# Scan phase: ordering between the ScalarE copies into the hi buffer and the GpSimd residual subtracts where one scan direction hands over to the next

A Trainium2 kernel in raw Bass, reviewed for correctness before it was run.

## The reference

~~~python
import numpy as np
import jax
import jax.numpy as jnp
def _softmax(x, axis=-1):
    return jax.nn.softmax(x, axis=axis)
def _gelu(x):
    return jax.nn.gelu(x, approximate=True)
def _silu(x):
    return jax.nn.silu(x)
def _sigmoid(x):
    return jax.nn.sigmoid(x)
def _layernorm(x, axis=-1, eps=1e-5):
    m = jnp.mean(x, axis=axis, keepdims=True)
    v = jnp.var(x, axis=axis, keepdims=True)
    return (x - m) / jnp.sqrt(v + eps)
def _scatter_add(tgt, idx, src, axis=0):
    return tgt.at[idx].add(src)
def _segment_sum(src, seg, n):
    return jax.ops.segment_sum(src, seg, n)
kernel_name = 'mk_conv_preact_d2_conv_nchw48_2c24cf'
def setup_inputs(seed: int = 0):
    np.random.seed(seed)
    _w = jnp.asarray
    def _rec_inputs():
        import jax
        import jax.numpy as jnp
        _gk = jax.random.key(seed)
        x = -0.0002221 + 1 * jax.random.normal(jax.random.fold_in(_gk, 1), (2, 48, 512, 512), jnp.float32)
        return x
    x = _rec_inputs()
    def _L0_conv_setup():
        import jax, jax.numpy as jnp
        import numpy as np
        from jax import lax
        DIM = 48
        HEADS = 8
        NBLK = 4
        DN = ('NCHW', 'OIHW', 'NCHW')
        EPS = 1e-12
        def _to_blocks(t, b, heads, c, h1, w1, N):
            t = t.reshape(b, heads, c, h1, N, w1, N)
            t = t.transpose(0, 1, 2, 4, 6, 3, 5)
            return t.reshape(b, heads, c * N * N, h1 * w1)
        def _from_blocks(t, b, heads, c, h1, w1, N):
            t = t.reshape(b, heads, c, N, N, h1, w1)
            t = t.transpose(0, 1, 2, 5, 3, 6, 4)
            return t.reshape(b, heads * c, h1 * N, w1 * N)
        key = jax.random.key(seed)
        ks = jax.random.split(key, 5)
        return {'x': jax.random.normal(ks[0], (2, DIM, 512, 512), dtype=jnp.float32), 'qkv_w': jax.random.normal(ks[1], (3 * DIM, DIM, 1, 1), dtype=jnp.float32) * 0.05, 'dw_w': jax.random.normal(ks[2], (3 * DIM, 1, 3, 3), dtype=jnp.float32) * 0.05, 'proj_w': jax.random.normal(ks[3], (DIM, DIM, 1, 1), dtype=jnp.float32) * 0.05, 'temperature': jnp.ones((HEADS, 1, 1), dtype=jnp.float32)}
    _L0_conv_all = _L0_conv_setup()
    _L0_conv_in = {k: v for k, v in _L0_conv_all.items() if k in ('qkv_w', 'dw_w', 'proj_w', 'temperature', )}
    del _L0_conv_all
    def _L1_conv_setup():
        import jax, jax.numpy as jnp
        import numpy as np
        B, C, H, W = (32, 48, 64, 128)
        K = 5
        def _conv1d(x, w, b):
            y = jax.lax.conv_general_dilated(x, w, window_strides=(1,), padding=[(2, 2)], dimension_numbers=('NCH', 'OIH', 'NCH'))
            return y + b[None, :, None]
        key = jax.random.key(seed)
        ks = jax.random.split(key, 7)
        s = 0.02
        return {'x': jax.random.normal(ks[0], (B, C, H, W), dtype=jnp.float32), 'down_w': jax.random.normal(ks[1], (C, C, K), dtype=jnp.float32) * s, 'down_b': jax.random.normal(ks[2], (C,), dtype=jnp.float32) * s, 'right_w': jax.random.normal(ks[3], (C, C, K), dtype=jnp.float32) * s, 'right_b': jax.random.normal(ks[4], (C,), dtype=jnp.float32) * s, 'left_w': jax.random.normal(ks[5], (C, C, K), dtype=jnp.float32) * s, 'left_b': jax.random.normal(ks[6], (C,), dtype=jnp.float32) * s}
    _L1_conv_all = _L1_conv_setup()
    _L1_conv_in = {k: v for k, v in _L1_conv_all.items() if k in ('down_w', 'down_b', 'right_w', 'right_b', 'left_w', 'left_b', )}
    del _L1_conv_all
    return {
        "x": x,
        "L0_conv_qkv_w": _L0_conv_in["qkv_w"],
        "L0_conv_dw_w": _L0_conv_in["dw_w"],
        "L0_conv_proj_w": _L0_conv_in["proj_w"],
        "L0_conv_temperature": _L0_conv_in["temperature"],
        "L1_conv_down_w": _L1_conv_in["down_w"],
        "L1_conv_down_b": _L1_conv_in["down_b"],
        "L1_conv_right_w": _L1_conv_in["right_w"],
        "L1_conv_right_b": _L1_conv_in["right_b"],
        "L1_conv_left_w": _L1_conv_in["left_w"],
        "L1_conv_left_b": _L1_conv_in["left_b"],
    }
def reference(x, L0_conv_qkv_w, L0_conv_dw_w, L0_conv_proj_w, L0_conv_temperature, L1_conv_down_w, L1_conv_down_b, L1_conv_right_w, L1_conv_right_b, L1_conv_left_w, L1_conv_left_b):
    import jax
    import jax.numpy as jnp
    def _L0_conv_ref(x, qkv_w, dw_w, proj_w, temperature):
        import jax, jax.numpy as jnp
        import numpy as np
        from jax import lax
        DIM = 48
        HEADS = 8
        NBLK = 4
        DN = ('NCHW', 'OIHW', 'NCHW')
        EPS = 1e-12
        def _to_blocks(t, b, heads, c, h1, w1, N):
            t = t.reshape(b, heads, c, h1, N, w1, N)
            t = t.transpose(0, 1, 2, 4, 6, 3, 5)
            return t.reshape(b, heads, c * N * N, h1 * w1)
        def _from_blocks(t, b, heads, c, h1, w1, N):
            t = t.reshape(b, heads, c, N, N, h1, w1)
            t = t.transpose(0, 1, 2, 5, 3, 6, 4)
            return t.reshape(b, heads * c, h1 * N, w1 * N)
        b, _, h, w = x.shape
        N = NBLK
        h_pad = -h % N
        w_pad = -w % N
        if h_pad or w_pad:
            x = jnp.pad(x, ((0, 0), (0, 0), (0, h_pad), (0, w_pad)), mode='reflect')
        h_after, w_after = (h + h_pad, w + w_pad)
        h1, w1 = (h_after // N, w_after // N)
        qkv = lax.conv_general_dilated(x, qkv_w, (1, 1), 'VALID', dimension_numbers=DN)
        qkv = lax.conv_general_dilated(qkv, dw_w, (1, 1), ((1, 1), (1, 1)), dimension_numbers=DN, feature_group_count=3 * DIM)
        q, k, v = jnp.split(qkv, 3, axis=1)
        c = DIM // HEADS
        q = _to_blocks(q, b, HEADS, c, h1, w1, N)
        k = _to_blocks(k, b, HEADS, c, h1, w1, N)
        v = _to_blocks(v, b, HEADS, c, h1, w1, N)
        q = q / jnp.maximum(jnp.linalg.norm(q, axis=-1, keepdims=True), EPS)
        k = k / jnp.maximum(jnp.linalg.norm(k, axis=-1, keepdims=True), EPS)
        attn = jnp.einsum('bhcn,bhdn->bhcd', q, k) * temperature
        attn = jax.nn.softmax(attn, axis=-1)
        out = jnp.einsum('bhcd,bhdn->bhcn', attn, v)
        out = _from_blocks(out, b, HEADS, c, h1, w1, N)
        out = lax.conv_general_dilated(out, proj_w, (1, 1), 'VALID', dimension_numbers=DN)
        return out[:, :, :h, :w]
    def _L1_conv_ref(x, down_w, down_b, right_w, right_b, left_w, left_b):
        import jax, jax.numpy as jnp
        import numpy as np
        B, C, H, W = (32, 48, 64, 128)
        K = 5
        def _conv1d(x, w, b):
            y = jax.lax.conv_general_dilated(x, w, window_strides=(1,), padding=[(2, 2)], dimension_numbers=('NCH', 'OIH', 'NCH'))
            return y + b[None, :, None]
        Bb, Cc, Hh, Ww = x.shape
        def step(w, b):
            def f(carry, inp):
                nxt = inp + _conv1d(carry, w, b)
                return (nxt, nxt)
            return f
        xs = jnp.moveaxis(x, 2, 0)
        d0 = xs[0]
        _, d_rest = jax.lax.scan(step(down_w, down_b), d0, xs[1:])
        D = jnp.concatenate([d0[None], d_rest], 0)
        seq = jnp.concatenate([D[Hh - 3::-1], D[Hh - 1:Hh]], 0)
        u0 = D[Hh - 1]
        _, u_rest = jax.lax.scan(step(down_w, down_b), u0, seq)
        U = jnp.concatenate([u0[None], u_rest], 0)[::-1]
        ws = jnp.moveaxis(jnp.moveaxis(U, 0, 2), 3, 0)
        r0 = ws[0]
        _, r_rest = jax.lax.scan(step(right_w, right_b), r0, ws[1:])
        R = jnp.concatenate([r0[None], r_rest], 0)
        l0 = R[Ww - 1]
        _, l_rest = jax.lax.scan(step(left_w, left_b), l0, R[Ww - 2::-1])
        L = jnp.concatenate([l0[None], l_rest], 0)[::-1]
        return jnp.moveaxis(L, 0, 3)
    def _gn(v, G=16, eps=1e-5):
        B_, C_, H_, W_ = v.shape
        g = v.reshape(B_, G, C_ // G, H_, W_)
        m = jnp.mean(g, axis=(2, 3, 4), keepdims=True)
        s = jnp.var(g, axis=(2, 3, 4), keepdims=True)
        return ((g - m) / jnp.sqrt(s + eps)).reshape(v.shape)
    def _ln_c(v, eps=1e-6):
        m = jnp.mean(v, axis=1, keepdims=True)
        s = jnp.var(v, axis=1, keepdims=True)
        return (v - m) / jnp.sqrt(s + eps)
    def _ln_t(v, eps=1e-5):
        m = jnp.mean(v, axis=-1, keepdims=True)
        s = jnp.var(v, axis=-1, keepdims=True)
        return (v - m) / jnp.sqrt(s + eps)
    def _to_tokens(v):
        B_, C_, H_, W_ = v.shape
        return v.reshape(B_, C_, H_ * W_).transpose(0, 2, 1)
    def _from_tokens(t, like):
        B_, C_, H_, W_ = like.shape
        return t.transpose(0, 2, 1).reshape(B_, C_, H_, W_)
    x = x + _L0_conv_ref(_gn(x), L0_conv_qkv_w, L0_conv_dw_w, L0_conv_proj_w, L0_conv_temperature)
    x = x + _L1_conv_ref(_gn(x), L1_conv_down_w, L1_conv_down_b, L1_conv_right_w, L1_conv_right_b, L1_conv_left_w, L1_conv_left_b)
    return x
_drawn_inputs = setup_inputs
def setup_inputs(seed=0):
    import zlib
    import numpy as np
    out = dict(_drawn_inputs(seed))
    spreads = {'L0_conv_temperature': (1.0, 0.6)}
    factors = {'L0_conv_qkv_w': 8.0,
     'L0_conv_dw_w': 8.0,
     'L0_conv_proj_w': 8.0,
     'L1_conv_right_b': 4.413,
     'L1_conv_left_b': 3.663,
     'L1_conv_down_b': 3.069}
    for name, (base, spread) in spreads.items():
        noise = np.random.default_rng([zlib.crc32(name.encode()), seed]).standard_normal(out[name].shape)
        drawn = base * np.exp(spread * noise) if base else spread * noise
        out[name] = jnp.asarray(drawn.astype(out[name].dtype))
    for name, factor in factors.items():
        out[name] = (out[name] * factor).astype(out[name].dtype)
    return out
~~~

## The kernel before

This version failed with a data race:

~~~text
RaceCondition: Single-core race (core 0)
WRITE(hi) without proper synchronization with prior op READ(hi) which is Pool instruction #1049, but this WRITE is only synchronized with Pool instructions through #1048.
Prior Instruction I-16266 :  PL TensorTensor wait:S[state_done0]>=R[Pool_tmp_16262] out=[dt.float32r@lo_set+1:[[516, 112], [1, 256]]] in=[dt.float32@lines1_set+15872:[[16384, 112], [1, 256]], dt.float32r@hi_set+259:[[1032, 112], [1, 256]]] op=AluOpType.subtract  update:S[lo_ready0]++1
Current Instruction I-17698 : ACT TensorCopy wait:S[rough_ready0]>=514 out=[dt.float32r@hi_set+259:[[1032, 112], [1, 256]]] in=[dt.float32@rough_set+256:[[1024, 112], [1, 256]]]  update:S[hi_ready0]++1
~~~

Parts that the change does not touch are left out, as marked.

~~~python
from contextlib import ExitStack
import concourse.bass as bass
from concourse import mybir
F32 = mybir.dt.float32
F32R = mybir.dt.float32r
ALU = mybir.AluOpType
ACT = mybir.ActivationFunctionType
AX = mybir.AxisListType
B, C, H, W = 2, 48, 512, 512
HEADS = 8
HC = C // HEADS
N = 4
TOK = W // N
HD = HC * N * N
ODD = 64
PP = ODD + C
T = 16
G = H // T
NP = T // 2
NB = T // N
W2 = W // 2
K = 5
GN_EPS = 1e-5
WAYS = ("down", "up", "right", "left")
GROUP = C // 16
def flat(ap):
    return ap.rearrange("p a b -> p (a b)")
def program(nc, x, wqkv, dwqkv, projT, temp, down_w, down_b, right_w, right_b, left_w, left_b,
            gstat, gsel, g112, ident, out):
    def dram(name, shape):
        return nc.dram_tensor(name, shape, F32).ap()
# ... lines 32 to 37 left out
    with ExitStack() as whole:
        def sem(name):
            return whole.enter_context(nc.semaphore(name))
        def keep(name, shape, dt=F32):
            return whole.enter_context(nc.sbuf_tensor(name, shape, dt))
        x1_stats = keep("x1_stats", [PP, B, G * NP, 6])
        g112_sb = keep("g112_sb", [PP, PP])
        with ExitStack() as before_scan:
            def until_scan(name, shape, dt=F32):
                return before_scan.enter_context(nc.sbuf_tensor(name, shape, dt))
# ... lines 48 to 69 left out
def setup_and_stats(nc, sem, x, wqkv, dwqkv, gstat, gsel, g112, ident, tap_high, tap_low, edge_high, edge_low,
                    mean0, negmean0, g112_sb, eye):
    CH, FM = 8192, 512
    BC = 128
    NCH = B * C * H * W // BC // CH
    PER = CH // FM
    QKV = 3 * C
    xv = x.rearrange("b c h w -> (b c h w)").rearrange("(p n f) -> p n f", p=BC, f=CH)
    with ExitStack() as ctx:
        def sb(name, shape):
            return ctx.enter_context(nc.sbuf_tensor(name, shape, F32))
# ... lines 81 to 94 left out
        ps_mean = ctx.enter_context(nc.psum_tensor("ps_mean", [BC, 512], F32))
        ps_sel = ctx.enter_context(nc.psum_tensor("ps_sel", [128, 512], F32))
# ... lines 97 to 102 left out
        NPARAM = 4 + 2 * 5 + 8 + 12
# ... lines 104 to 184 left out
def attention(nc, sem, x, tap_high, tap_low, edge_high, edge_low, mean0, negmean0, temp, eye, v_blocks, attT):
    HQ = 2 * HEADS
    QKV = 3 * C
    NT = NB * G
    CASTS = N + 2
    EDGE = 64
    with ExitStack() as ctx:
        def sb(name, shape, dt=F32):
            return ctx.enter_context(nc.sbuf_tensor(name, shape, dt))
# ... lines 194 to 196 left out
        with ExitStack() as inner:
            def sbi(name, shape, dt=F32):
                return inner.enter_context(nc.sbuf_tensor(name, shape, dt))
            def psum(name, shape):
                return inner.enter_context(nc.psum_tensor(name, shape, F32))
# ... lines 202 to 224 left out
            LOADS = 9
# ... lines 226 to 239 left out
            with nc.Block() as block:
# ... lines 241 to 247 left out
                def _(sp):
                    def load(b, n, s, top=False, end=False):
                        def rows(shift):
                            if top and shift < 0:
                                return slice(1, N), slice(0, N - 1)
                            if end and shift > 0:
                                return slice(0, N - 1), slice(H - N + 1, H)
                            return slice(0, N), bass.ds(N * n + shift, N)
# ... lines 256 to 276 left out
                def _(act):
# ... lines 278 to 287 left out
                    def v_block(b, n, g, i):
                        half = i // 2
                        if i % 2 == 0 and not (isinstance(g, int) and g == 0):
                            act.wait_ge(v_stored[b][half], 16 * g)
                        act.wait_ge(vt_done[b], n + 1)
# ... lines 293 to 308 left out
                    def group(b, g, first=False, last=False):
                        for i in range(NB):
                            n = NB * g + i
                            s = (i + 1) % 2
                            to_b, to_n = b, n + 1
                            if last and i == NB - 1:
                                to_b, to_n = b + 1, 0
                            def casts(*ks):
# ... lines 317 to 319 left out
                            if to_b < B:
                                if last and i == NB - 2:
                                    act.wait_ge(end_filled[b], 1)
                                if not (first and i == 0):
                                    act.wait_ge(conv_done[b], N * n)
                                arrive(to_b, to_n, s)
                            casts(0, 1, 2)
                            if not (first and i < 2):
                                act.wait_ge(gram_done[b], n - 1)
                                act.wait_ge(vt_done[b], n - 1)
                            take(b, n, i, 0)
                            casts(3)
                            if not (first and i == 0):
                                square(b, n - 1, i - 1, first and i == 1)
                            casts(4)
                            take(b, n, i, 1)
                            casts(5)
                            if not (first and i == 0):
                                v_block(b, n - 1, g if i else g - 1, (i - 1) % NB)
                            take(b, n, i, 2)
# ... lines 340 to 358 left out
                def _(pe):
# ... lines 360 to 386 left out
                    def block_of(b, n, i, fresh):
                        pe.wait_ge(low_ready[b], n + 1)
                        for dy in range(N):
                            if not (fresh and i == 0 and dy < 2):
                                pe.wait_ge(dve_moved[b], N * n + dy - 1)
                            row(b, i, dy)
                            if dy == 0 and not (fresh and i == 0):
                                gram_block(b, n - 1, 1 - i)
                                if not (fresh and i == 1):
                                    pe.wait_ge(vt_moved[b], n - 1)
                                v_transposes(b, n - 1, 1 - i)
# ... lines 398 to 415 left out
                def _(v):
# ... lines 417 to 456 left out
                    def group(b, g, first=False, last=False):
                        for i in range(NB):
                            n = NB * g + i
                            s = (i + 1) % 2
                            to_b, to_n = b, n + 1
                            if last and i == NB - 1:
                                to_b, to_n = b + 1, 0
                            def lows(*ks):
# ... lines 465 to 469 left out
                            lows(2, 3)
                            if not (first and i == 0):
                                add_squares(b, n - 1, first and i == 1)
                            add_up(b, n, i, 1)
                            lows(4, 5)
                            add_up(b, n, i, 2)
                            add_up(b, n, i, 3)
                            if last and i == NB - 3:
                                v.wait_ge(low_ready[b], NT - 2)
                                fill_end(b)
                            if last and i == NB - 2 and b + 1 < B:
                                v.wait_ge(low_ready[b], NT)
                                fill_top(b + 1)
# ... lines 483 to 497 left out
def softmax(nc, sem, sumsq, ones, gram_sb, temp, eye, attT):
    HQ = 2 * HEADS
    with ExitStack() as ctx:
        def sb(name, shape):
            return ctx.enter_context(nc.sbuf_tensor(name, shape, F32))
# ... lines 503 to 511 left out
        ps = ctx.enter_context(nc.psum_tensor("att_ps", [HD, 2, 512], F32))
# ... lines 513 to 580 left out
def mix_values(nc, sem, b, x, projT, eye, attT, v_blocks, x1_scan, x1_stats):
    NM = N * N // 2
    NBANK = 4
    with ExitStack() as ctx:
        def sb(name, shape):
            return ctx.enter_context(nc.sbuf_tensor(f"{name}_b{b}", shape, F32))
# ... lines 587 to 594 left out
        a_ps = ctx.enter_context(nc.psum_tensor(f"a_ps{b}", [TOK, 2, 512], F32))
        t_ps = ctx.enter_context(nc.psum_tensor(f"t_ps{b}", [PP, NM, TOK], F32))
        o_ps = ctx.enter_context(nc.psum_tensor(f"o_ps{b}", [PP, NBANK, 512], F32))
# ... lines 598 to 606 left out
        with nc.Block() as block:
# ... lines 608 to 646 left out
            def _(pe):
                def project(g, s, ms, first):
                    for m in ms:
                        if not (first and m < NBANK):
                            pe.wait_ge(summed, N * g + m // 2 - 1)
                        nc.tensor.matmul(o_ps[:, m % NBANK], projd[:], flat(turned[:, s, m]),
# ... lines 653 to 660 left out
                def group(g, s, first):
                    pe.wait_ge(v_landed[s], 8 * (g - s) + 16)
                    for i in range(NB):
                        n = NB * g + i
                        if not (first and i == 0):
                            pe.wait_ge(taken, n)
                        for h in range(HEADS):
# ... lines 668 to 670 left out
                        if i:
                            turn(n - 1, (i - 1) % 2, first and i == 1)
                        if not first:
                            if i == 0:
# ... lines 675 to 686 left out
            def _(act):
# ... lines 688 to 690 left out
                def group(g, s, first):
                    for i in range(NB):
                        n = NB * g + i
                        if not (first and i < 2):
                            act.wait_ge(turn_done, n - 1)
                        act.wait_ge(att_done, n + 1)
                        take(0, i % 2)
                        take(1, i % 2).then_inc(taken, 1)
                        if i:
                            if i == 1 and not (isinstance(g, int) and g < 2):
                                act.wait_ge(o_done, NM * (g - 1))
                            turned_out(n - 1, s, i - 1)
# ... lines 703 to 752 left out
def scans(nc, sem, weights, x1_stats, g112_sb, x1_scan, d_rows, u_cols, r_cols, l_rows):
    LP = W2
    RING = 8
    LEAD = 4
    NSETS = len(weights)
    TAPS_OF = {"down": 0, "up": 0, "right": 1, "left": 2}
    IN = {"down": 0, "up": 1, "right": 1, "left": 0}
    LOADS = {"down": 4, "up": 2, "right": 1, "left": 1}
    STORES = {"down": 1, "up": 2, "right": 1, "left": 4}
    KEPT = {"down": (0, 0), "up": (1, 1), "right": (1, 0), "left": (1, 1)}
    FIRST_RIGHT = 1 + 2 * B
    with ExitStack() as ctx:
        def sb(name, shape, dt=F32):
            return ctx.enter_context(nc.sbuf_tensor(name, shape, dt))
        def psum(name):
            return ctx.enter_context(nc.psum_tensor(name, [PP, B, 512], F32))
# ... lines 769 to 790 left out
        conv_done, low_done, rough_ready = per_batch("conv_done"), per_batch("low_done"), per_batch("rough_ready")
        hi_ready, state_done, lo_ready = per_batch("hi_ready"), per_batch("state_done"), per_batch("lo_ready")
        normed = sem("normed")
        loaded = {way: [sem(f"{way}_loaded{s}") for s in range(2)] for way in WAYS}
        stored = {way: [sem(f"{way}_stored{s}") for s in range(2)] for way in WAYS}
        laid = {way: sem(f"{way}_laid") for way in ("up", "left")}
        skipped_in, first_right = sem("skipped_in"), sem("first_right")
        def states0(way):
            return W * WAYS.index(way)
        def convs0(way):
            return (W - 1) * WAYS.index(way)
        def arriving(way, s):
            return lines[IN[way]][:, s if way == "down" else 1 - s]
        def leaving(way, s):
            return lines[1 - IN[way]][:, s]
        def landed(way, g, s):
            return 8 * LOADS[way] * (g - s) + 16 * LOADS[way] * (1 - KEPT[way][s])
        def line(way, s, k, b, kept=False):
            if way == "down":
                return arriving(way, s).rearrange("p (b t n) -> p b t n", b=B, t=T)[:, b, k]
            if way == "right":
                return arriving(way, s).rearrange("p (b n t) -> p b n t", b=B, t=T)[:, b, :, k]
            at = T - 1 - k
            if kept and way == "up":
                back = T * s + k
                if back == 2 * T - 1:
# ... lines 817 to 824 left out
        with nc.Block() as block:
            @block.sync
            def _(sp):
                def one(t, g):
                    return t[bass.ds(g, 1)]
                def load_down(g, s):
                    for b in range(B):
                        for q in range(2):
                            sp.dma_start(arriving("down", s)[ODD * q:ODD * q + C].rearrange("p (b x) -> p b x", b=B)[:, b],
                                         x1_scan[b, :, bass.ds(g, 1), q].rearrange("c g t n -> c (g t n)")
                                         ).then_inc(loaded["down"][s], 16)
                def load_up(g, s, last=False):
                    rows = arriving("up", s).rearrange("p (t x) -> p t x", t=T)
# ... lines 838 to 847 left out
                def consumed(way, g):
                    for b in range(B):
                        sp.wait_ge(rough_ready[b], states0(way) + T * g - T)
                def store_rows(way, dst, g, s):
                    for b in range(B):
                        sp.wait_ge(state_done[b], states0(way) + T * g + T)
                    sp.dma_start(one(dst, g).rearrange("g p a b c -> (g p) (a b c)"), leaving(way, s)).then_inc(stored[way][s], 16)
                def all_laid(way, g):
# ... lines 856 to 882 left out
                with sp.Fori(1, G // 2) as i:
                    for s in range(2):
                        consumed("down", 2 * i + s)
                        load_down(2 * i + s, s)
                        store_rows("down", d_rows, 2 * i + s - 2, s)
                for s in range(2):
                    store_rows("down", d_rows, G - 2 + s, s)
                for s in range(2):
                    sp.wait_ge(stored["down"][s], 16 * (G // 2 - 1))
                sp.dma_start(skipped[:].rearrange("p b n -> p (b n)"),
                             one(d_rows, G - 3)[:, :, T - 1].rearrange("g p b n -> (g p) (b n)")).then_inc(skipped_in, 16)
                every_store("down")
                for s in range(2):
                    consumed("up", 2 + s)
# ... lines 897 to 910 left out
                for b in range(B):
                    sp.wait_ge(rough_ready[b], states0("up") + T * (G - 1))
                for s in range(2):
                    sp.wait_ge(stored["up"][s], 16 * STORES["up"] * (G // 2 - 1))
# ... lines 915 to 938 left out
            def _(pe):
                def steps(way, g, start):
                    high, low = w_hi[:, TAPS_OF[way]], w_lo[:, TAPS_OF[way]]
                    done = states0(way) + T * g
                    for k in range(start, 2 * T):
                        for b in range(B):
# ... lines 945 to 950 left out
                            for shift in range(3):
                                nc.tensor.matmul(ps_low[:, b, 0:LP], low[:, shift], hi[:, b, (k - 1) % 2, shift:shift + LP],
                                                 start=shift == 0, stop=False)
                            pe.wait_ge(lo_ready[b], done + k)
                            for shift in range(3):
                                last = nc.tensor.matmul(ps_low[:, b, 0:LP], high[:, shift], lo[:, b, shift:shift + LP],
                                                        start=False, stop=shift == 2)
                            last.then_inc(low_done[b], 1)
                pe.wait_ge(mean_ready, 1)
                nc.tensor.matmul(gn_ps[:, 0, 0:B], g112_sb[:], mean[:], start=True, stop=True).then_inc(group_mean, 1)
                pe.wait_ge(var_ready, 1)
                nc.tensor.matmul(gn_ps[:, 1, 0:B], g112_sb[:], var[:], start=True, stop=True).then_inc(group_var, 1)
                pe.wait_ge(taps_ready, 2)
                for way in WAYS:
                    steps(way, 0, 1)
                    with pe.Fori(1, G // 2) as i:
                        steps(way, 2 * i, 0)
            @block.vector
            def _(v):
                n = [0]
                def link(ins):
                    n[0] += 1
                    ins.then_inc(gn1_step, 1)
                    v.wait_ge(gn1_step, n[0])
                nc.vector.memset(w_sb[:], 0.0)
                nc.vector.memset(b_sb[:], 0.0).then_inc(taps_clear, 1)
                for b in range(B):
                    link(nc.vector.bn_aggr(mv[:, b], x1_stats[:, b]))
                nc.vector.tensor_copy(mean[:], mv[:, :, 0]).then_inc(mean_ready, 1)
                nc.vector.memset(hi[:].bitcast(F32), 0.0)
                nc.vector.memset(lo[:].bitcast(F32), 0.0).then_inc(edges_clear, 1)
                v.wait_ge(group_mean, 1)
                link(nc.vector.tensor_copy(gm[:], gn_ps[:, 0, 0:B]))
                link(nc.vector.tensor_tensor(off[:], mean[:], gm[:], ALU.subtract))
                link(nc.vector.tensor_tensor(off[:], off[:], off[:], ALU.mult))
                nc.vector.tensor_tensor(var[:], mv[:, :, 1], off[:], ALU.add).then_inc(var_ready, 1)
                v.wait_ge(group_var, 1)
                nc.vector.tensor_scalar(var[:], gn_ps[:, 1, 0:B], GN_EPS, None, ALU.add).then_inc(sum_ready, 1)
                v.wait_ge(root_ready, 1)
                inverse_root(nc, link, gn1_scale[:], var[:], root[:])
                nc.vector.scalar_tensor_tensor(gn1_bias[:], gm[:], -1.0, gn1_scale[:], ALU.mult, ALU.mult).then_inc(scale_ready, 1)
                v.wait_ge(params, 16 * NSETS * (2 * K + 2))
                nc.vector.tensor_copy(w_hi[:], w_sb[:]).then_inc(taps_ready, 1)
                v.wait_ge(taps_ready, 1)
                nc.vector.tensor_tensor(w_lo[:], w_sb[:], w_hi[:], ALU.subtract).then_inc(taps_ready, 1)
                def arrived(way, g, s, k, kept):
                    if way == "down":
                        if k % 2 == 0:
                            v.wait_ge(normed, T * g + k + 2)
                    elif kept and KEPT[way][s]:
                        if way == "up" and s == 1 and k == T - 1:
                            v.wait_ge(skipped_in, 16)
                    elif k == 0:
                        v.wait_ge(loaded[way][s], landed(way, g, s))
                def room(way, g, s, k, kept):
                    if way in laid:
                        if k % LEAD == 0:
                            v.wait_ge(laid[way], (T // LEAD) * g + k // LEAD - 1)
                    elif k == 0:
                        if not kept:
                            v.wait_ge(stored[way][s], 8 * STORES[way] * (g - s))
                        elif way == "right":
                            v.wait_ge(stored["up"][s], 16 * STORES["up"] * (G // 2))
                def steps(way, g, start, kept=False):
                    done = states0(way) + T * g
                    convs = convs0(way) + T * g
                    bias = b_sb[:, TAPS_OF[way]:TAPS_OF[way] + 1]
                    for k in range(start, 2 * T):
                        s = k // T
                        arrived(way, g + s, s, k % T, kept)
                        if not (kept and way in laid and k < RING):
                            room(way, g + s, s, k % T, kept)
                        for b in range(B):
                            v.wait_ge(conv_done[b], convs + k)
                            nc.vector.scalar_tensor_tensor(rough[:, b, k % 2], ps[:, b, 0:LP], bias, line(way, s, k % T, b, kept),
                                                           ALU.add, ALU.add).then_inc(rough_ready[b], 1)
                            v.wait_ge(low_done[b], convs + k)
                            v.wait_ge(rough_ready[b], done + k + 1)
                            nc.vector.tensor_tensor(state(way, s, k, b), ps_low[:, b, 0:LP], rough[:, b, k % 2],
                                                    ALU.add).then_inc(state_done[b], 1)
                for way in WAYS:
                    if way == "down":
                        arrived(way, 0, 0, 0, True)
                    elif way == "right":
                        v.wait_ge(first_right, 16 * FIRST_RIGHT)
                        room(way, 0, 0, 0, True)
                    else:
                        for b in range(B):
                            v.wait_ge(state_done[b], states0(way))
                    for b in range(B):
                        nc.vector.tensor_copy(rough[:, b, 0], line(way, 0, 0, b, True)).then_inc(rough_ready[b], 1)
                        nc.vector.tensor_copy(state(way, 0, 0, b), line(way, 0, 0, b, True)).then_inc(state_done[b], 1)
                    steps(way, 0, 1, True)
                    with v.Fori(1, G // 2) as i:
                        steps(way, 2 * i, 0)
            @block.gpsimd
            def _(pool):
                def steps(way, g):
                    done = states0(way) + T * g
                    for k in range(2 * T):
                        for b in range(B):
                            pool.wait_ge(hi_ready[b], done + k + 1)
                            pool.wait_ge(state_done[b], done + k + 1)
                            nc.gpsimd.tensor_tensor(lo[:, b, 1:LP + 1], state(way, k // T, k, b), hi[:, b, k % 2, 1:LP + 1],
                                                    ALU.subtract).then_inc(lo_ready[b], 1)
                for s in range(2):
                    nc.gpsimd.memset(arriving("down", s)[32:64], 0.0).then_inc(between_clear, 1)
                pool.wait_ge(between_clear, 2)
                pool.wait_ge(edges_clear, 1)
                for way in WAYS:
                    if way != "down":
                        for b in range(B):
                            pool.wait_ge(lo_ready[b], states0(way))
                    with pool.Fori(0, G // 2) as i:
                        steps(way, 2 * i)
            @block.scalar
            def _(act):
                def normalise(s, k, n, b):
                    rows = arriving("down", s).rearrange("p (b t n) -> p b t n", b=B, t=T)[:, b, k:k + n]
                    return nc.scalar.activation(rows, rows, ACT.Identity, bias=gn1_bias[:, b:b + 1], scale=gn1_scale[:, b:b + 1])
                def lay(way, s, k, j):
                    b, m = (j // 4, j % 4) if way == "up" else (j // 2, j % 2)
                    at = RING - LEAD - k % RING
                    if way == "left":
                        to = leaving(way, s).rearrange("p (b n t) -> p b n t", b=B, t=T)[:, b, :, T - LEAD - k + 2 * m:T - LEAD - k + 2 * m + 2]
                        return nc.scalar.copy(to, ring[:, at + 2 * m:at + 2 * m + 2, b].rearrange("p t n -> p n t"))
                    r, q = m // 2, m % 2
                    h = (T - LEAD - k) // 2
                    tile = leaving(way, s).rearrange("p (b c h m q) -> p b h c m q", b=B, c=W // T, h=NP, q=2)
                    rows = ring[ODD * q:ODD * q + C, at + r:at + LEAD:2, b]
                    return nc.scalar.copy(tile[ODD * r:ODD * r + C, b, h:h + LEAD // 2, :, :, q],
                                          rows.rearrange("p t (c m) -> p t c m", c=W // T))
                def lay_block(way, g, s, k, at, of):
                    n_ops = 8 if way == "up" else 4
                    if at == 0 and k == 0 and not (isinstance(g, int) and g < 2):
                        act.wait_ge(stored[way][s], 8 * STORES[way] * (g - s))
                    if at == 0:
                        for b in range(B):
                            act.wait_ge(state_done[b], states0(way) + T * g + k + LEAD)
                    for j in range(n_ops * at // of, n_ops * (at + 1) // of):
                        ins = lay(way, s, k, j)
                    if at == of - 1:
                        ins.then_inc(laid[way], 1)
                def steps(way, g, first=False, last=False):
                    for k in range(2 * T):
                        for b in range(B):
                            act.wait_ge(rough_ready[b], states0(way) + T * g + k + 1)
                            nc.scalar.copy(hi[:, b, k % 2, 1:LP + 1], rough[:, b, k % 2]).then_inc(hi_ready[b], 1)
                            if way in laid and not (first and k < LEAD):
                                behind = k - LEAD - k % LEAD
                                gone, s = (g + behind // T, behind // T) if behind >= 0 else (g - 1, 1)
                                lay_block(way, gone, s, behind % T, 2 * (k % LEAD) + b, 2 * LEAD)
                        if way == "down":
                            ahead = k - k % 2 + LEAD
                            if ahead < 2 * T or not last:
                                s = (ahead // T) % 2
                                group = g + ahead // T
                                if ahead % T == 0 and k % 2 == 0:
                                    act.wait_ge(loaded[way][s], landed(way, group, s))
                                normalise(s, ahead % T, 2, k % 2).then_inc(normed, 1)
                act.wait_ge(taps_clear, 1)
                for n, (taps, bias) in enumerate(weights):
                    for r in range(2):
                        act.dma_start(b_sb[ODD * r:ODD * r + C, n:n + 1], bias).then_inc(params, 16)
                        for shift in range(3):
                            for q in range(2):
                                k = 2 * (shift - 1) + r - q + K // 2
                                if 0 <= k < K:
                                    act.dma_start(w_sb[ODD * r:ODD * r + C, n, shift, ODD * q:ODD * q + C],
                                                  taps[k]).then_inc(params, 16)
                act.wait_ge(sum_ready, 1)
                nc.scalar.activation(root[:], var[:], ACT.Sqrt).then_inc(root_ready, 1)
                act.wait_ge(edges_clear, 1)
                act.wait_ge(scale_ready, 1)
                act.wait_ge(loaded["down"][0], landed("down", 0, 0))
                for k in range(0, LEAD, 2):
                    for b in range(B):
                        normalise(0, k, 2, b).then_inc(normed, 1)
                for way in WAYS:
                    steps(way, 0, first=True)
                    with act.Fori(1, G // 2 - 1) as i:
                        steps(way, 2 * i)
                    steps(way, G - 2, last=True)
                    if way in laid:
                        for at in range(2 * LEAD):
                            lay_block(way, G - 1, 1, T - LEAD, at, 2 * LEAD)
def final_sum(nc, sem, x1_scan, l_rows, out):
    FP = 128
    RUN = T * W
    NCH = B * C * G // FP
    with ExitStack() as ctx:
        def sb(name, shape):
            return ctx.enter_context(nc.sbuf_tensor(name, shape, F32))
        xt = sb("fin_x", [FP, 2, 2, T, W2])
        lt = sb("fin_l", [FP, 2, 2, W // T, NP, T])
        o_t = sb("fin_out", [FP, 2, T, W])
        x_in = [sem(f"fin_x_in{s}") for s in range(2)]
        l_in = [sem(f"fin_l_in{s}") for s in range(2)]
        added = sem("fin_added")
        stored = [sem(f"fin_stored{s}") for s in range(2)]
        x_runs = x1_scan.rearrange("b c g q t w -> (b c g q t w)").rearrange("(j p f) -> j p f", p=FP, f=RUN)
        l_runs = l_rows.rearrange("b c g r w h t -> (b c g r w h t)").rearrange("(j p f) -> j p f", p=FP, f=RUN)
        o_runs = out.rearrange("b c h w -> (b c h w)").rearrange("(j p f) -> j p f", p=FP, f=RUN)
        with nc.Block() as block:
            @block.sync
            def _(sp):
                def load(j, s):
                    sp.dma_start(xt[:, s].rearrange("p q t w -> p (q t w)"),
                                 x_runs[bass.ds(j, 1)].rearrange("j p f -> (j p) f")).then_inc(x_in[s], 16)
                    sp.dma_start(lt[:, s].rearrange("p r c h t -> p (r c h t)"),
                                 l_runs[bass.ds(j, 1)].rearrange("j p f -> (j p) f")).then_inc(l_in[s], 16)
                for s in range(2):
                    load(s, s)
                with sp.Fori(1, NCH // 2) as i:
                    for s in range(2):
                        sp.wait_ge(added, 2 * i + s - 1)
                        load(2 * i + s, s)
            @block.scalar
            def _(act):
                def store(j, s):
                    act.wait_ge(added, j + 1)
                    act.dma_start(o_runs[bass.ds(j, 1)].rearrange("j p f -> (j p) f"),
                                  o_t[:, s].rearrange("p t w -> p (t w)")).then_inc(stored[s], 16)
                with act.Fori(0, NCH // 2) as i:
                    for s in range(2):
                        store(2 * i + s, s)
                for s in range(2):
                    act.wait_ge(stored[s], 16 * (NCH // 2))
            @block.vector
            def _(v):
                def add(j, s, first):
                    v.wait_ge(x_in[s], 8 * (j - s) + 16)
                    v.wait_ge(l_in[s], 8 * (j - s) + 16)
                    if not first:
                        v.wait_ge(stored[s], 8 * (j - s))
                    for r in range(2):
                        for q in range(2):
                            ins = nc.vector.tensor_tensor(
                                o_t[:, s, r:T:2, q:W:2].rearrange("p h (c m) -> p h c m", m=NP),
                                xt[:, s, q, r:T:2].rearrange("p h (c m) -> p h c m", m=NP),
                                lt[:, s, r, :, :, q:T:2].rearrange("p c h m -> p h c m"), ALU.add)
                    ins.then_inc(added, 1)
                for s in range(2):
                    add(s, s, True)
                with v.Fori(1, NCH // 2) as i:
                    for s in range(2):
                        add(2 * i + s, s, False)
def constants():
    import numpy as np
    parts = 128 // (B * 16)
    group = np.arange(128) // parts
    same = (group[:, None] == group[None, :]).astype(np.float32) / np.float32(parts)
    chan = np.arange(B * C) // GROUP
    gsel = np.zeros((128, 2, B, 128), np.float32)
    taps = np.concatenate([np.arange(32)] * 3 + [np.arange(32, C)] * 2)
    edge = np.concatenate([np.arange(32, C)] * 8)
    g112 = np.zeros((PP, PP), np.float32)
    for lay, of in enumerate((taps, edge)):
        for b in range(B):
            gsel[:, lay, b] = (group[:, None] == chan[None, b * C + of]) / np.float32(parts)
    own = (chan[:C, None] == chan[None, :C]).astype(np.float32) / np.float32(GROUP)
    for r in range(2):
        for q in range(2):
            g112[ODD * r:ODD * r + C, ODD * q:ODD * q + C] = own / 2
    return {"gstat": same, "gsel": gsel, "g112": g112, "ident": np.eye(TOK, dtype=np.float32)}
def kernel(**inputs):
    import numpy as np
    import concourse.bacc as bacc
    from concourse.bass_utils import run_bass_kernel_spmd as run
    a = {k: np.asarray(v) for k, v in inputs.items()}
    qkv = a["L0_conv_qkv_w"].reshape(3, HEADS, HC, C)
    dw = a["L0_conv_dw_w"].reshape(3, HEADS, HC, 3, 3)[..., ::-1]
    arrays = {
        "x": a["x"],
        "wqkv": np.concatenate([qkv[:2].transpose(3, 1, 0, 2).reshape(C, 2 * C), qkv[2].reshape(C, C).T], 1),
        "dwqkv": np.concatenate([dw[:2].transpose(3, 4, 1, 0, 2).reshape(3, 3, 2 * C),
                                 dw[2].transpose(2, 3, 0, 1).reshape(3, 3, C)], 2),
        "projT": a["L0_conv_proj_w"].reshape(C, C).T,
        "temp": a["L0_conv_temperature"].reshape(1, HEADS),
    }
    for way in ("down", "right", "left"):
        arrays[f"{way}_w"] = a[f"L1_conv_{way}_w"].transpose(2, 1, 0)
        arrays[f"{way}_b"] = a[f"L1_conv_{way}_b"].reshape(C, 1)
    arrays.update(constants())
    arrays = {k: np.ascontiguousarray(v) for k, v in arrays.items()}
    nc = bacc.Bacc("TRN2", target_bir_lowering=False, num_devices=1)
    args = {k: nc.dram_tensor(k, v.shape, mybir.dt.from_np(v.dtype), kind="ExternalInput").ap() for k, v in arrays.items()}
    out = nc.dram_tensor("out", (B, C, H, W), F32, kind="ExternalOutput").ap()
    program(nc, out=out, **args)
    r = run(nc, [arrays], core_ids=[0])
    return r.results[0]["out"]
~~~

## The change

Each recurrence state is split into a rounded part `hi`, copied by ScalarE from `rough`, and a residual `lo`, which GpSimd forms as `state - hi`; TensorE convolves both. Inside a direction, the next convolution's wait on `lo_ready` already shows that GpSimd has finished with a `hi` slot before ScalarE refills it. The last state of a direction feeds no convolution, so ScalarE now waits on `lo_ready[b]` reaching `states0(way)` before it writes state 1 of "up", "right" and "left". The wait sits outside the loops and costs one check per batch and direction.

~~~diff
--- before.py
+++ after.py
@@ -1094,8 +1094,10 @@
                 def steps(way, g, first=False, last=False):
                     for k in range(2 * T):
                         for b in range(B):
                             act.wait_ge(rough_ready[b], states0(way) + T * g + k + 1)
+                            if first and k == 1 and way != "down":
+                                act.wait_ge(lo_ready[b], states0(way))
                             nc.scalar.copy(hi[:, b, k % 2, 1:LP + 1], rough[:, b, k % 2]).then_inc(hi_ready[b], 1)
                             if way in laid and not (first and k < LEAD):
                                 behind = k - LEAD - k % LEAD
                                 gone, s = (g + behind // T, behind // T) if behind >= 0 else (g - 1, 1)
~~~

## The check

The check is the build for the chip, then a run in the instruction-level simulator with its race detector on. The run must end, and the outputs must be finite and agree with the reference within bounds. The ways it can end:

A. it passes
B. a data race: two accesses to the same memory (SBUF, PSUM or DRAM) that nothing orders, a PSUM bank conflict among them
C. a semaphore race: a wait that different increments can meet, or an increment or clear that is not ordered with a wait and can change what the wait sees
D. deadlock or hang: instructions wait on each other for ever, whether the build finds the cycle, the simulator stops, or the run times out
E. NaN or inf turns up in an output or on the way
F. wrong values: finite, but they differ from the reference by more than the check allows
G. a read of memory that was never written or still holds another tile's data, or an access out of bounds
H. the build refuses the kernel: no space, an operand or instruction that the hardware rules do not allow, or a check of the builder such as low-precision accumulation
I. the chip stops the program with an error

## The review, before the run

**The reported race.** `hi` has two slots per batch, chosen by `k % 2`. A direction has 512 states, so its last state, 511, uses slot 1. GpSimd reads that slot for `lo`. The next writer of slot 1 is ScalarE at state 1 of the following direction, gated before the change only by `rough_ready >= 514`. That count depends on convolution 1, which needs the new state 0's `hi`. It does not need the old state 511's `lo`.

The new line waits for `lo_ready[b] >= states0(way)`, which is 512, 1024 or 1536. GpSimd increments `lo_ready[b]` once per state, so these values are reached exactly when the last subtract of the previous direction completes. The wait is inside the `b` loop and covers both batches.

**State 0 (slot 0).** The previous user is state 510. Convolution 511 waits for `lo` of 510 and reads `hi` of 510. Its `low_done` gates `state_done` of 511, after which VectorE writes the new `rough[:, b, 0]` in program order. Ordered.

**State 2 onward.** `rough_ready` of state k+2 needs `conv_done` of k+2. TensorE issues that after its `lo_ready` wait for state k. Ordered.

**Deadlock.** The last subtract needs `hi_ready[b]` and `state_done[b]` at 512·n. ScalarE has already issued its last `hi` copy, and VectorE needs nothing further from ScalarE to finish state 511. For "up", the last ring-room wait is at state 508 and needs `laid >= 126`; block 125 is laid by ScalarE state 507. No cycle.

**Semaphore.** Only GpSimd increments `lo_ready[b]`, and nothing clears it. The wait value is a Python integer outside any `Fori`. No ambiguity.

**Other buffers at a hand-over.**
- `rough` slot 1: VectorE rewrites it after convolution 1, which follows a `hi` copy issued after ScalarE's read of state 511. Safe.
- `lo`: `pool.wait_ge(lo_ready[b], states0(way))` orders the write after write, and TensorE's last read is behind `state_done` of 511. Safe.
- `lines[1]`: GpSimd's late read of "down" state 511 precedes "up" `lo` 0 in GpSimd order, and so convolution 1 and state 2. "Up" reloads wait for 16 or more consumed states. Safe.
- VectorE rereading its own states: `v.wait_ge(state_done[b], states0(way))` for "up" and "left". Safe.
- `lines[0]` taken over by "right": `room` waits for all "up" stores in each slot, and `first_right` covers its five input DMAs. Safe.
- Ring: VectorE at state K waits for `laid >= K/4 - 1`, exactly the block it overwrites. "Left" skips the first eight states, but all "up" lay operations precede "right" `hi` copies on ScalarE. Safe.
- Lay targets: groups 0 and 1 write lines whose earlier VectorE readers precede the awaited `state_done`. Later groups wait for `8 * STORES * (g - s)`. Safe.

**Layouts.** `lay` for "left" maps ring index `at + j` to column `T - LEAD - k + j`, which matches the reversed order. With four operations over eight pieces, `at == 7` still issues operation 3, so `ins` exists. `final_sum` waits match one 16-count per slot, and its strided views agree in shape.

**Build.** The change adds only a semaphore wait. Stacked waits before one instruction already occur on GpSimd, and no allocation changes.

**Least trusted.** The previous run stopped at "up" state 1, so later work has no run behind it. The SP code that loads "up", "right" and "left" and stores "up" and "left" is partly omitted. The visible counts are consistent: two loads per "up" group, `1 + 2 * B` first loads for "right", four stores per "left" group. A missing DMA wait there would be the likeliest remaining fault. The hi/lo split keeps the dropped term small, so numerics look sound.

Chances: A 0.77, B 0.10, C 0.02, D 0.03, E 0.01, F 0.04, G 0.02, H 0.005, I 0.005.

Forecast: A

## The result

The version passed the check. It also gave the right result on a Trainium2 chip.

## Why

**What the earlier run shows.** The reported write has `wait:S[rough_ready0]>=514`. The `hi` copy waits for `states0(way) + T * g + k + 1`, and 512 + 0 + 1 + 1 = 514, so it is "up", state 1, batch 0. Its target `hi_set+259` is slot 1: a row of 1032 elements is two batches times two slots of 258, and 259 = 258 + 1.

The prior read takes `lines1_set+15872`, which is 8192 + 7680. That is half `s = 1` and, with 512 elements per time step, step 15. Batch 0's read there fits the last state of "down", 511, also in slot 1.

**Why the hole existed only at a hand-over.** Inside a direction, state j refills the slot that GpSimd read for state j-2. `rough` of state j needs convolution j. TensorE issues that after `pe.wait_ge(lo_ready[b], done + k)` for convolution j-1, which proves that residual j-2 is done.

Between directions one link is missing. State 0 comes from a `tensor_copy` and not from a convolution, so for batch 0 no TensorE wait covers the residual of state 511 before convolution 1 of "up". The last wait, for convolution 511, reached only 511 residuals, states 0 to 510. Batch 1 is already ordered by a longer chain: VectorE writes its `rough` of state 1 after waiting for `low_done[0]` of convolution 1, TensorE gives that after `lo_ready[0]` at 513, and GpSimd's subtract behind that count follows `pool.wait_ge(lo_ready[b], states0(way))` for both batches.

**What closes it.** `act.wait_ge(lo_ready[b], states0(way))` asks for 512, 1024 or 1536. GpSimd adds one per state and batch, so the count is reached when the last subtract of the old direction completes. The Trainium skill's "GPSIMD Engine Reference" states that an instruction completes only when reads and writes are done on all eight cores, so the increment also covers the read of `hi`.

State 0 needs no such wait. Its slot 0 was last read for state 510, and convolution 511 already waited for that. The residual buffer has its own guard at the same seam: `pool.wait_ge(lo_ready[b], states0(way))`.

**Why it does not hang.** In code order, ScalarE issues the `hi` copy of state 511 first, then that of state 0, then the new wait. The holder, GpSimd's subtract of state 511, needs `hi_ready` and `state_done` at 512. ScalarE has already issued its part. VectorE's room wait at state 508 of "up" needs `laid` at 126, and ScalarE gives the 126th increment in its state 507.

**Small slips that would break it (not run).**
- `states0(way) - 1` would be met by the residual of state 510 and leave the race open.
- `states0(way) + 2` would ask for the residual of state 1, which needs the very copy that stands behind the wait. That is a deadlock.
- A wait limited to "up" would leave the starts of "right" and "left" open by the same reading.

**What decides and what stays open.** The two versions differ only in this wait. One stopped with the race and the other passed, so the wait removes that race. The earlier run stopped at "up" state 1, so it did not test the "right" and "left" hand-overs without the wait; their need for it comes from reading the code.

The order between VectorE's read of `ps_low` and the next convolution's first matmul into it is not visible in the printed lines; lines 945 to 950 are left out. Much of the SP code is left out too. The pass shows that these hold in the simulator, not by which line.

## On a chip

A simulator pass does not show whether the chip rounds float32r in the `hi` copies as the simulator does; nothing shown settles that in detail, and the right result on the Trainium2 chip is the only evidence. The chip run also does not show whether the old race would have given wrong numbers there, since no chip run of the version before is shown.

## The review in hindsight

The forecast was right. The deciding step was: "GpSimd increments `lo_ready[b]` once per state, so these values are reached exactly when the last subtract of the previous direction completes." It followed from identifying the reported write as state 1 of the new direction and seeing that convolution 1 does not need the old residual.

Going on to state 0 and to state 2 onward was equally useful. It showed that one state per hand-over lacked an order, so one wait per batch and direction is enough. The deadlock check placed ScalarE's earlier copies before the wait.

One real gap: the list of buffers at a hand-over leaves out the PSUM tensors `ps` and `ps_low`. The printed code issues the first `ps_low` matmuls before the `lo_ready` wait, so their reuse deserved a line, if only to say that lines left out must order it. The completed "down" direction in the earlier run supports it, since no race was reported there.

## What to carry to other kernels

When a double buffer is protected by a chain through another engine, check the seams between loops or phases, where a step of that chain may be skipped: here state 0 was a copy and not a convolution. Find the last reader of each slot before the seam and the first writer after it, and count the semaphore value that proves the reader is done. For a wait added at such a seam, check that its value can be reached without any instruction that stands behind it, and that every batch and direction is ordered, by the wait or by another chain.
